# A change to a kernel

A Trainium2 kernel in raw Bass. Each change is traced through the code before it is run; then its result is given, and at the end why.

## The inputs

From the reference program:

~~~python
kernel_name = 'mk_vit_tower_postln_d2_tok_img1024_r4_203a34'
~~~

The reference program's inputs, by name, type and shape:

~~~text
x: float32 [4, 1, 512, 256]
L0_tok_w_qkv: float32 [768, 256]
L0_tok_b_qkv: float32 [768]
L0_tok_w_out: float32 [256, 256]
L0_tok_b_out: float32 [256]
L0_attn_wq: float32 [256, 256]
L0_attn_wk: float32 [256, 256]
L0_attn_wv: float32 [256, 256]
L0_attn_wg: float32 [256, 256]
L0_attn_wo: float32 [256, 256]
L0_ffn_router_weight: float32 [8, 256]
L0_ffn_router_bias: float32 [8]
L0_ffn_gate_up_proj: float32 [8, 256, 1024]
L0_ffn_gate_up_bias: float32 [8, 1024]
L0_ffn_down_proj: float32 [8, 512, 256]
L0_ffn_down_bias: float32 [8, 256]
L1_attn_Wq: float32 [256, 272]
L1_attn_bq: float32 [272]
L1_attn_Wk: float32 [256, 256]
L1_attn_bk: float32 [256]
L1_attn_Wv: float32 [256, 256]
L1_attn_bv: float32 [256]
L1_attn_Wo: float32 [256, 256]
L1_attn_bo: float32 [256]
L1_attn_qn_w: float32 [16]
L1_attn_kn_w: float32 [16]
L1_ffn_gate_w: float32 [8, 256]
L1_ffn_expert_bias: float32 [8]
L1_ffn_w_up: float32 [8, 352, 256]
L1_ffn_w_down: float32 [8, 256, 352]
L1_ffn_shared_w_up: float32 [352, 256]
L1_ffn_shared_w_down: float32 [256, 352]
~~~

## The kernel

This version passes the check below. Parts that the changes do not touch are left out, as marked.

~~~python
from contextlib import ExitStack
import numpy as np
import concourse.bass as bass
from concourse import mybir
F32 = mybir.dt.float32
BF16 = mybir.dt.bfloat16
I32 = mybir.dt.int32
U32 = mybir.dt.uint32
ALU = mybir.AluOpType
ACT = mybir.ActivationFunctionType
AX_X = mybir.AxisListType.X
P = 128
B = 4
S = 512
D = 256
H = 16
HD = D // H
KD = D // P
TT = S // P
NT = B * TT
HG = H // 4
Q_PART = (0, 0, 0, 1, 1, 2)
K_PART = (0, 1, 2, 0, 1, 0)
SK = HD * len(Q_PART)
E = 8
FI = 512
# ... lines 27 to 33 stand in the diff
RMS_EPS = 1e-6
class Chain:
    def __init__(self, eng, sem):
        self.eng, self.sem, self.n = eng, sem, 0
    def mark(self, ins):
        ins.then_inc(self.sem, 1)
# ... lines 40 to 55 left out
def attention_order(kind):
    softmax = kind != "ret"
    if kind == "tok":
        prepare = [(3, "qk", 0), (5, "qk", 2), (7, "qk", 1), (9, "qk", 3)]
    else:
        prepare = [(3, "turn_h", 0), (3, "turn_h", 1)] + [(4 + t, "rows", t) for t in range(TT)]
        if kind == "rms":
            prepare += [(5 + t, "square", t) for t in range(TT)] + [(8, "root", 0), (9, "norm", 0)]
        prepare += [(10 + i, "qk", f) for i, f in enumerate((0, 2, 1, 3))]
# ... lines 65 to 68 left out
    if kind != "tok":
# ... lines 70 to 73 left out
    items = [(what, 0, i) for _, what, i in prepare]
    if not softmax:
        items += [("values_in", 0, t) for t in range(TT)]
    for u in range(-lead, B * H):
# ... lines 78 to 80 left out
        if softmax and u + lead < B * H:
# ... lines 82 to 101 left out
        elif b + ahead < B:
            items += [(what, b + ahead, i) for at, what, i in prepare if at == h]
    items += [("values", B - 1, 2 * (HG - 1)), ("values", B - 1, 2 * HG - 1)]
    items += [(what, B - 2, i) for at, what, i in finish if at >= H]
    items += [(what, B - 1, i) for _, what, i in finish]
    return items
def attention(nc, kind, env, dram):
    tok, ret, rmsn = kind == "tok", kind == "ret", kind == "rms"
    softmax = not ret
    htok, ident = env["htok"], env["ident"]
    scratch = dram["scratch"]
    NW = {"tok": 768, "ret": 1024, "rms": 784}[kind]
    WV = NW - 512
    P_SLOTS = 6
    PCOLS = TT * S if softmax else TT * S - P * (1 + 2 + 3)
    order = attention_order(kind)
    ring_items = [x for x in order if x[0] in ("turn_h", "rows", "qk", "row_max", "turn_max", "values_in")]
    ring_at = {use: n for n, use in enumerate(ring_items)}
    out_uses = [x for x in order if x[0] in ("turn_o", "turn_back", "project_o", "turn_r", "route")]
    out_at = {use: n for n, use in enumerate(out_uses)}
# ... lines 122 to 126 left out
    with ExitStack() as ctx:
        def sb(name, shape, dt=F32):
            return ctx.enter_context(nc.sbuf_tensor(f"{kind}_{name}", shape, dt))
        def ps(name, shape, dt=F32):
            return ctx.enter_context(nc.psum_tensor(f"{kind}_{name}", shape, dt))
        sem = semaphores(nc, ctx, f"{kind}_")
        w_in = sb("w_in", [P, KD, NW])
        w_o = sb("w_o", [P, KD, D])
        loads = [(w_in[:, :, :], dram[f"{kind}_w_in"].rearrange("(k p) n -> p k n", p=P)),
                 (w_o[:, :, :], dram[f"{kind}_w_o"].rearrange("(k p) n -> p k n", p=P))]
        if softmax:
            bias_o = sb("bias_o", [P, D])
            loads.append((bias_o[:, :], dram[f"{kind}_b_o"].partition_broadcast(P)))
# ... lines 140 to 143 left out
        if tok:
            bias_qk = sb("bias_qk", [P, 4])
            bias_v = sb("bias_v", [P, D])
            loads += [(bias_qk[:, :], dram["tok_b_qk"]), (bias_v[:, :], dram["tok_b_v"].partition_broadcast(P))]
        if rmsn:
# ... lines 149 to 153 left out
            squares = sb("squares", [P, 2, S])
            gate = sb("gate", [P, 2, TT, H])
            graw = sb("graw", [P, H])
            loads += [(bias_in[:, :], dram["rms_b_in"].partition_broadcast(P)), (norm_w[:, :], dram["rms_norm_w"])]
        if ret:
# ... lines 159 to 161 left out
            gate = sb("gate", [P, 2, TT, D])
            xcos = sb("xcos", [P, S])
            xsin = sb("xsin", [P, S])
            loads += [(causal[:, :], dram["causal"]),
                      (cos[:, :, :, :].rearrange("p t a r -> p t (a r)"), dram["cos"].rearrange("(t p) r -> p t r", p=P)),
                      (sin[:, :, :, :].rearrange("p t a r -> p t (a r)"), dram["sin"].rearrange("(t p) r -> p t r", p=P))]
        if not tok:
            router = sb("router", [P, KD, E])
            loads.append((router[:, :, :], dram[f"{kind}_router"].rearrange("(k p) e -> p k e", p=P)))
# ... lines 171 to 174 left out
            rot = sb("rot", [P, TT, S])
        ht = sb("ht", [P, 2, KD, S])
        left = sb("left", [P, 2, S])
        parts = sb("parts", [P, 2, 3, S], BF16)
        qs = sb("qs", [SK + 3, 2, H, S], BF16)
        ks = sb("ks", [SK + 3, 2, H, S], BF16)
        v = sb("v", [P, TT, H, 32])
        prob = sb("prob", [P, P_SLOTS, PCOLS])
        ot = sb("ot", [P, HG, S])
        otok = sb("otok", [P, TT, D])
        ot2 = sb("ot2", [P, KD, S])
        ring = ps("ring", [P, 2, S])
        score = ps("score", [P, 2, 2, S])
        valps = ps("valps", [P, S])
        outps = ps("outps", [P, S])
# ... lines 190 to 251 left out
        block = ctx.enter_context(nc.Block())
        @block.sync
        def _(sp):
            for dst, src in loads:
                sp.dma_start(dst, src).then_inc(weights_in, 16)
            for hook in env.get(f"{kind}_dmas", ()):
                hook(sp)
            def load_x(b):
                if b >= 2:
                    sp.wait_ge(ring_filled, ring_at["values_in", b - 2, TT - 1] + 1)
                sp.dma_start(ht[:, b % 2, :, :],
                             dram["x"].rearrange("(k p) n -> p k n", p=P)[:, :, b * S:(b + 1) * S]).then_inc(x_in[b % 2], 16)
            def save_parts(b, f):
                n = nth["split", b, f]
                heads = slice(8 * (f % 2), 8 * (f % 2) + 8)
                sp.wait_ge(parts_ready, n + 1)
                for g, part in enumerate(K_PART if f // 2 else Q_PART):
                    sp.dma_start(scratch[b, f // 2, HD * g:HD * g + HD, heads, :].rearrange("d h n -> h d n"),
                                 parts[:, n % 2, part, :]).then_inc(parts_saved[n % 2], 16)
            def stack(b, f):
                n = nth["split", b, f]
                heads = slice(8 * (f % 2), 8 * (f % 2) + 8)
                sp.wait_ge(parts_saved[n % 2], 96 * (n // 2 + 1))
                if b >= 2:
                    sp.wait_ge(score_filled, 2 * (H * (b - 2) + 8 * (f % 2) + 8))
                sp.dma_start((ks if f // 2 else qs)[0:SK, b % 2, heads, :].rearrange("p h n -> p (h n)"),
                             scratch[b, f // 2, :, heads, :].rearrange("p h n -> p (h n)")
                             ).then_inc(stacked[2 * (b % 2) + f % 2], 16)
            def max_rows(b, i):
                sp.wait_ge(mparts_ready, 2 * b + i + 1)
                for j in range(3):
                    sp.dma_start(qs[SK + j:SK + j + 1, b % 2, 8 * i:8 * i + 8, :].rearrange("o h (t q) -> o (h t) q", q=P),
                                 mparts[:, j, :]).then_inc(maxrows_in[i], 16)
            late = []
            for what, b, i in order:
# ... lines 287 to 289 left out
                if what == "values_in" and tok and i == TT - 1 and b + 2 < B:
# ... lines 291 to 308 left out
        @block.gpsimd
        def _(pool):
# ... lines 311 to 317 left out
            for what, b, i in order:
# ... lines 319 to 346 left out
                if what == "values_in" and rmsn:
                    pool.wait_ge(gexp_ready, n + 1)
                    pool.tensor_scalar(gate[:, b % 2, i, :], gate[:, b % 2, i, :], 1.0, None,
                                       ALU.add).then_inc(gate_ready, 1)
                if what == "deviation":
                    t = TT * b
                    pool.wait_ge(stats_ready, t + TT)
                    chain.mark(pool.tensor_scalar(rstd[:, t:t + TT], mv[:, t:t + TT, 1], 1.0, LN_EPS,
                                                  ALU.mult, ALU.add))
# ... lines 356 to 358 left out
        @block.tensor
        def _(pe):
# ... lines 361 to 417 left out
            def scores(b, i):
# ... lines 419 to 439 left out
                else:
                    if hh:
                        pe.wait_ge(prob_ready, hh)
                    for j, (kt, qt, nq, at) in enumerate(OFF):
# ... lines 444 to 446 left out
            def values(b, i):
# ... lines 448 to 458 left out
                if softmax:
                    blocks = [(kt, 0, TT, S * kt) for kt in (2 * piece, 2 * piece + 1)]
                else:
                    off = [(kt, qt, nq, S + S * (j // 2) + at) for j, (kt, qt, nq, at) in enumerate(OFF)]
                    blocks = [off[0], DIAG[0], off[2]] if piece == 0 else [off[1]] + DIAG[1:]
                for n, (kt, qt, nq, at) in enumerate(blocks):
# ... lines 465 to 515 left out
        @block.scalar
        def _(act):
            act.wait_ge(weights_in, 16 * len(loads))
            for what, b, i in order:
# ... lines 520 to 526 left out
                if what == "square":
# ... lines 528 to 575 left out
                if what == "values_in" and ret:
# ... lines 577 to 584 left out
                    act.activation(gate[:, b % 2, i, :], src[:, D:2 * D], ACT.Silu).then_inc(gate_ready, 1)
                if what == "values_in" and rmsn:
# ... lines 587 to 589 left out
                    act.activation(gate[:, b % 2, i, :], graw[:, :], ACT.Exp, scale=-1.0).then_inc(gexp_ready, 1)
# ... lines 591 to 597 left out
        def _(dve):
# ... lines 599 to 604 left out
            for what, b, i in order:
                n = nth[what, b, i]
                if what == "rows":
# ... lines 608 to 613 left out
                    else:
# ... lines 615 to 619 left out
                        dve.tensor_tensor(quad(xsin[:, :]), quad(src), both(sin[:, i, :, :]),
                                          ALU.mult).then_inc(rows_ready, 1)
# ... lines 622 to 627 left out
                if what == "norm":
# ... lines 629 to 631 left out
                    for t in range(TT):
                        r = spread(rms[:, 1, t, :].rearrange("p (a o) -> p a o", o=1), [P, 32, HD])
                        dve.tensor_tensor(heads(rot[:, t, :]), heads(rot[:, t, :]), r, ALU.mult).then_inc(rot_ready, 1)
                if what == "qk":
# ... lines 636 to 643 left out
                    elif rmsn:
                        dve.scalar_tensor_tensor(out=left[:, n % 2, :], in0=src, scalar=norm_w[:, i // 2:i // 2 + 1],
                                                 in1=part0, op0=ALU.mult, op1=ALU.subtract).then_inc(left_ready, 1)
# ... lines 647 to 652 left out
                if what == "turn_max":
# ... lines 654 to 657 left out
                    dve.tensor_scalar(negm[:, 0, :], src[0:H * TT // 2, 0:P], -1.0, None, ALU.mult).then_inc(negm_ready, 1)
# ... lines 659 to 670 left out
                if what == "scores" and ret and i % 2 == 0:
# ... lines 672 to 676 left out
                    dve.tensor_tensor(prob[:, hh % P_SLOTS, 0:S].rearrange("p (t n) -> p t n", n=P),
                                      score[:, 0, 0, :].rearrange("p (t n) -> p t n", n=P),
                                      spread(causal[:, :].rearrange("p (t n) -> p t n", t=1), [P, TT, P]),
                                      ALU.mult).then_inc(prob_diag, 1)
                if what == "turn_o":
# ... lines 682 to 685 left out
                    if ret:
                        dve.wait_ge(gate_ready, n + 1)
                        dve.tensor_tensor(heads(otok[:, i, :]), o[:, :, 0:HD], heads(gate[:, b % 2, i, :]),
                                          ALU.mult).then_inc(otok_ready, 1)
                        continue
                    r = rden[:, i, :]
                    if rmsn:
                        dve.wait_ge(gate_ready, n + 1)
                        chain.mark(dve.tensor_tensor(r, o[:, :, HD], gate[:, b % 2, i, :], ALU.mult))
# ... lines 695 to 699 left out
                    dve.tensor_tensor(heads(otok[:, i, :]), o[:, :, 0:HD],
                                      spread(r.rearrange("p (h o) -> p h o", o=1), [P, H, HD]),
                                      ALU.mult).then_inc(otok_ready, 1)
# ... lines 703 to 722 left out
                if what == "layernorm":
                    t = TT * b
                    dve.wait_ge(rstd_ready, b + 1)
                    for n in range(t, t + TT):
                        dve.tensor_scalar(htok[:, n, :], htok[:, n, :], mv[:, n, 0:1], rstd[:, n:n + 1],
                                          ALU.subtract, ALU.mult).then_inc(normed, 1)
# ... lines 729 to 732 left out
def moe(nc, layer, env, dram):
    first = layer == 0
    htok, ident = env["htok"], env["ident"]
    rows_in, rows_out = dram[f"slots{layer}"], dram[f"results{layer}"]
    XT = F32 if first else BF16
    with ExitStack() as outer:
        def sbo(name, shape, dt=F32):
            return outer.enter_context(nc.sbuf_tensor(f"m{layer}_{name}", shape, dt))
# ... lines 741 to 751 left out
        with ExitStack() as ctx:
            def sb(name, shape, dt=F32):
                return ctx.enter_context(nc.sbuf_tensor(f"r{layer}_{name}", shape, dt))
            def ps(name, shape, dt=F32):
                return ctx.enter_context(nc.psum_tensor(f"r{layer}_{name}", shape, dt))
            sem = semaphores(nc, ctx, f"r{layer}_")
            rb = sb("rb", [P, E])
            iota = sb("iota", [P, NS])
            before = sb("before", [P, P])
# ... lines 761 to 784 left out
            places = ps("places", [P, S])
            counts = ps("counts", [P, S])[:, 0:E]
            sofar = sb("sofar", [P, 2, NT, E])
            loads = [(rb[:, :], dram[f"r{layer}_b"].partition_broadcast(P)),
                     (iota[:, :], dram["iota"].partition_broadcast(P)),
                     (before[:, :], dram["before"]),
                     (upto[:, :, :].rearrange("p a b -> p (a b)"), dram["upto"].partition_broadcast(P))]
            if first:
                late = [(w_gu[:, :, e, :], dram["m0_w_gu"][e].rearrange("(k p) n -> p k n", p=P)) for e in range(E)]
                late += [(w_dn[:, :, e, :], dram["m0_w_dn"][e].rearrange("(k p) n -> p k n", p=P)) for e in range(E)]
                late += [(b_gu[:, e, :], dram["m0_b_gu"][e].partition_broadcast(P)) for e in range(E)]
                late += [(b_dn[:, e, :], dram["m0_b_dn"][e].partition_broadcast(P)) for e in range(E)]
            else:
                hT = sb("hT", [P, KD, NT * P])
                turned = ps("turned", [P, 2, S])
# ... lines 800 to 802 left out
                hid = sb("hid", [P, 2, HIDP // P, S])
                scaled = sb("scaled", [P, NT, 2, D], BF16)
                shup = ps("shup", [P, 2, S])
                shdn = ps("shdn", [P, 2, S])
                late = [(s_up[:, :, :], dram["s_up"].rearrange("(k p) n -> p k n", p=P)),
                        (s_dn[:, :, :], dram["s_dn"].rearrange("(k p) n -> p k n", p=P))]
# ... lines 809 to 829 left out
            HC = HIDP // P
            block = ctx.enter_context(nc.Block())
            @block.sync
            def _(sp):
                for dst, src in loads:
                    sp.dma_start(dst, src).then_inc(loaded, 16)
                for dst, src in late:
                    sp.dma_start(dst, src).then_inc(weights_in, 16)
                if not first:
                    for i in range(2 * E):
                        e, up = i // 2, i % 2 == 0
                        if i >= 2:
                            sp.wait_ge(cast_done, i - 1)
                        n = KD * HIDP if up else HC * D
                        src = dram["m1_w_up" if up else "m1_w_dn"][e].rearrange("(k p) n -> p k n", p=P)
                        sp.dma_start(raw[:, i % 2, 0:n].rearrange("p (k n) -> p k n", k=KD if up else HC),
                                     src).then_inc(raw_in[i % 2], 16)
                else:
                    sp.wait_ge(weights_in, 16 * len(late))
            @block.tensor
            def _(pe):
# ... lines 851 to 859 left out
                def shared_up(b):
# ... lines 861 to 863 left out
                    for c in range(HC):
# ... lines 865 to 867 left out
                        for k in range(KD):
                            mm = pe.matmul(shup[:, u % 2, :], s_up[:, k, P * c:P * c + P],
                                           hT[:, k, S * b:S * b + S], start=(k == 0), stop=(k == KD - 1))
# ... lines 871 to 896 left out
                if not first:
                    for b in range(B):
                        if b + 1 < B:
                            shared_up(b + 1)
                        if b + 2 < B:
                            turn(b + 2)
                        shared_down(b)
            @block.scalar
            def _(act):
# ... lines 906 to 910 left out
                if not first:
                    def take(u):
                        act.wait_ge(turned_filled, u + 1)
                        b, k = u // KD, u % KD
                        act.activation(hT[:, k, S * b:S * b + S], turned[:, u % 2, :], ACT.Copy).then_inc(ht_ready, 1)
                    def cast(i):
                        e, up = i // 2, i % 2 == 0
                        n = KD * HIDP if up else HC * D
                        act.wait_ge(raw_in[i % 2], 16 * (i // 2 + 1))
                        dst = (w_up if up else w_dn)[:, e, :, :].rearrange("p k n -> p (k n)")
                        act.activation(dst, raw[:, i % 2, 0:n], ACT.Copy).then_inc(cast_done, 1)
                    def relu(b):
                        for c in range(HC):
                            act.wait_ge(up_filled, HC * b + c + 1)
                            if b >= 2 and c == 0:
                                act.wait_ge(dn_filled, 2 * (b - 1))
                            act.activation(hid[:, b % 2, c, :], shup[:, (HC * b + c) % 2, :],
                                           ACT.Relu).then_inc(relu_ready, 1)
                    take(0)
                    take(1)
                    for b in range(B):
                        relu(b)
                        if b + 1 < B:
# ... lines 934 to 937 left out
            @block.gpsimd
            def _(pool):
                pool.memset(ones[:, :], 1.0).then_inc(ones_set, 1)
                pool.wait_ge(slots_ready, 1)
                pool.wait_ge(*env["slots_cleared"][layer])
                for n in range(NT):
                    if not first:
                        pool.wait_ge(scaled_ready, n + 1)
                    for k in range(2):
                        src = htok[:, n, :] if first else scaled[:, n, k, :]
                        pool.indirect_dma_start(rows_in, bass.IndirectOffsetOnAxis(ap=slot[:, n, k:k + 1], axis=0),
                                                src, None).then_inc(sent, 16)
                pool.wait_ge(sent, 16 * 2 * NT)
            @block.vector
            def _(dve):
# ... lines 953 to 961 left out
                if first:
# ... lines 963 to 969 left out
                    then(dve.tensor_tensor(score[:, :, :], score[:, :, :], over_experts(total[:, :]), ALU.mult))
# ... lines 971 to 990 left out
                step, at = 1, 0
                while step < NT:
                    dve.tensor_copy(sofar[:, 1 - at, 0:step, :], sofar[:, at, 0:step, :])
                    then(dve.tensor_tensor(sofar[:, 1 - at, step:NT, :], sofar[:, at, step:NT, :],
                                           sofar[:, at, 0:NT - step, :], ALU.add))
                    step, at = 2 * step, 1 - at
                dve.tensor_copy(sofar[:, 1, :, :], sofar[:, 0, :, :]).then_inc(sofar_ready, 1)
                for k in range(2):
                    chain.mark(dve.tensor_tensor(prod[:, k, :, :], pick[:, k, :, :], score[:, :, :], ALU.mult))
# ... lines 1000 to 1007 left out
                then(dve.tensor_tensor(tri[:, :, :], upto[:, :, :],
                                       spread(tiles[:, :].rearrange("p (a b) -> p a b", a=1), [P, E, E]), ALU.mult))
                then(dve.tensor_reduce(upto_e[:, :], tri[:, :, :], AX_X, ALU.add))
                then(dve.tensor_tensor(base[:, :], upto_e[:, :], tiles[:, :], ALU.subtract))
                then(dve.tensor_scalar(base[:, :], base[:, :], float(P), None, ALU.mult))
                then(dve.tensor_tensor(place[:, :, :], places[:, 0:NT * E].rearrange("p (n e) -> p n e", e=E),
                                       over_tiles(base[:, :]), ALU.add))
                for k in range(2):
                    chain.mark(dve.tensor_tensor(prod[:, k, :, :], pick[:, k, :, :], place[:, :, :], ALU.mult))
# ... lines 1017 to 1021 left out
                if not first:
                    def square(b):
                        for u in range(HC * b, HC * b + HC):
                            dve.wait_ge(relu_ready, u + 1)
                            x = hid[:, b % 2, u % HC, :]
                            dve.tensor_tensor(x, x, x, ALU.mult).then_inc(hid_ready, 1)
                    def scale(n):
                        dve.tensor_scalar(scaled[:, n, 0, :], htok[:, n, :], weight[:, n, 0:1], None, ALU.mult)
                        dve.tensor_scalar(scaled[:, n, 1, :], htok[:, n, :], weight[:, n, 1:2], None,
                                          ALU.mult).then_inc(scaled_ready, 1)
# ... lines 1032 to 1038 left out
                    square(0)
# ... lines 1040 to 1044 left out
                if not first:
                    for b in range(B):
                        if b + 1 < B:
                            square(b + 1)
# ... lines 1049 to 1054 left out
        with ExitStack() as ctx:
            def sb(name, shape, dt=F32):
                return ctx.enter_context(nc.sbuf_tensor(f"t{layer}_{name}", shape, dt))
            def ps(name, shape, dt=F32):
                return ctx.enter_context(nc.psum_tensor(f"t{layer}_{name}", shape, dt))
            sem = semaphores(nc, ctx, f"t{layer}_")
# ... lines 1061 to 1063 left out
        with ExitStack() as ctx:
            def sb(name, shape, dt=F32):
                return ctx.enter_context(nc.sbuf_tensor(f"c{layer}_{name}", shape, dt))
            sem = semaphores(nc, ctx, f"c{layer}_")
# ... lines 1068 to 1081 left out
            block = ctx.enter_context(nc.Block())
            @block.gpsimd
            def _(pool):
                pool.memset(eps[:, :], LN_EPS).then_inc(eps_set, 1)
                for n in range(NT):
                    for k in range(2):
                        pool.indirect_dma_start(got[:, n, k, :], None, rows_out,
                                                bass.IndirectOffsetOnAxis(ap=slot[:, n, k:k + 1], axis=0)
                                                ).then_inc(fetched[n // GRP], 16)
            @block.scalar
            def _(act):
                act.wait_ge(eps_set, 1)
                for g in range(NT // GRP):
                    act.wait_ge(stats_ready, GRP * (g + 1))
                    act.activation(root[:, GRP * g:GRP * g + GRP], mv[:, GRP * g:GRP * g + GRP, 1], ACT.Sqrt,
                                   bias=eps[:, 0:1]).then_inc(root_ready, 1)
            @block.vector
            def _(dve):
                chain = Chain(dve, dve_step)
                def normalise(g):
                    dve.wait_ge(root_ready, g + 1)
                    chain.mark(dve.reciprocal(rstd[:, GRP * g:GRP * g + GRP], root[:, GRP * g:GRP * g + GRP]))
                    chain.wait()
                    for n in range(GRP * g, GRP * g + GRP):
                        dve.tensor_scalar(htok[:, n, :], htok[:, n, :], mv[:, n, 0:1], rstd[:, n:n + 1],
                                          ALU.subtract, ALU.mult).then_inc(normed, 1)
                for n in range(NT):
                    if n % GRP == 0:
                        dve.wait_ge(fetched[n // GRP], 16 * 2 * GRP)
                    y = htok[:, n, :]
                    for k in range(2):
                        if first:
                            chain.mark(dve.scalar_tensor_tensor(out=y, in0=got[:, n, k, :],
                                                                scalar=weight[:, n, k:k + 1], in1=y,
                                                                op0=ALU.mult, op1=ALU.add))
                        else:
                            chain.mark(dve.tensor_tensor(y, y, got[:, n, k, :], ALU.add))
                        chain.wait()
                    chain.mark(dve.bn_stats(stats[:, :], y))
                    chain.wait()
                    dve.bn_aggr(mv[:, n, :], stats[:, :]).then_inc(stats_ready, 1)
                    dve.wait_ge(stats_ready, n + 1)
                    if n % GRP == GRP - 1:
                        normalise(n // GRP)
            if not first:
                @block.sync
                def _(sp):
                    out = dram["out"].rearrange("(t p) d -> p t d", p=P)
                    for n in range(0, NT, 4):
                        sp.wait_ge(normed, n + 4)
                        sp.dma_start(out[:, n:n + 4, :], htok[:, n:n + 4, :]).then_inc(stored, 16)
                    sp.wait_ge(stored, 16 * (NT // 4))
def in_steps(eng, first, last, step, unroll=2):
    turns = (last - first) // unroll
    if turns > 1:
        with eng.Fori(0, turns) as i:
            for d in range(unroll):
                step(i * unroll + (first + d), (first + d) % unroll)
    else:
        turns = 0
    for j in range(first + unroll * turns, last):
        step(j, j % unroll)
def tiles_first(nc, env, sb, ps, sem, ctx, t):
# ... lines 1145 to 1173 left out
    y_filled = sem("y_filled")
    y_ready = sem("y_ready")
    y_saved = [sem(f"y_saved{i}") for i in range(2)]
    block = ctx.enter_context(nc.Block())
    def of_expert(eng, j):
        return eng.value_load(expert[0:1, bass.ds(j, 1)], min_val=0, max_val=E - 1)
    @block.sync
    def _(sp):
        def rows(ap, j):
            return ap[bass.ds(j * P, P), :]
        def load(j, q):
            sp.dma_start(xin[:, q, :], rows(t["rows_in"], j)).then_inc(x_in[q], 16)
        def step(j, q):
            sp.wait_ge(x_turned, j - 1)
# ... lines 1188 to 1196 stand in the diff
            pe.wait_ge(x_in[q], 8 * (j - q) + 16)
            if not early:
                pe.wait_ge(xT_ready, j)
            for k in range(KD):
                mm = pe.transpose(x_ps[:, k, :], xin[:, q, P * k:P * k + P], ident[:, :])
            mm.then_inc(x_turned, 1)
        def gate(j, q, early=False):
            e = of_expert(pe, j)
            pe.wait_ge(xT_ready, j + 1)
            if not early:
                pe.wait_ge(g_ready, j - 1)
            for k in range(KD):
                mm = pe.matmul(g_ps[:, q, :], xT[:, q, k, :],
                               t["w_gu"][:, k, bass.ds(e, 1), 0:FI].rearrange("p o n -> p (o n)"),
                               start=(k == 0), stop=(k == KD - 1))
            mm.then_inc(g_filled, 1)
            return e
        def up(j, q, e, early=False):
            if not early:
                pe.wait_ge(u_ready, j - 1)
            for k in range(KD):
                mm = pe.matmul(u_ps[:, q, :], xT[:, q, k, :],
                               t["w_gu"][:, k, bass.ds(e, 1), FI:2 * FI].rearrange("p o n -> p (o n)"),
                               start=(k == 0), stop=(k == KD - 1))
            mm.then_inc(u_filled, 1)
        def turn_a(j, q, early=False):
            pe.wait_ge(a_ready, j + 1)
            if not early:
                pe.wait_ge(aT_ready, j)
            for k in range(KF):
                mm = pe.transpose(a_ps[:, k, :], act_t[:, q, P * k:P * k + P], ident[:, :])
            mm.then_inc(a_turned, 1)
        def down(j, q, early=False):
            e = of_expert(pe, j)
            pe.wait_ge(aT_ready, j + 1)
            if not early:
                pe.wait_ge(y_ready, j)
            for k in range(KF):
                mm = pe.matmul(y_ps[:, 0:D], aT[:, q, k, :],
                               t["w_dn"][:, k, bass.ds(e, 1), :].rearrange("p o n -> p (o n)"),
                               start=(k == 0), stop=(k == KF - 1))
# ... lines 1238 to 1268 stand in the diff
            act.wait_ge(x_turned, j + 1)
            act.activation(xT[:, q, :, :], x_ps[:, 0:KD, :], ACT.Copy).then_inc(xT_ready, 1)
        def sigmoid(j, q):
            act.wait_ge(g_min, j + 1)
            act.activation(sig[:, q, :], g[:, q, :], ACT.Sigmoid, scale=1.702).then_inc(sig_ready, 1)
        def take_a(j, q):
            act.wait_ge(a_turned, j + 1)
            act.activation(aT[:, q, :, :], a_ps[:, :, :], ACT.Copy).then_inc(aT_ready, 1)
        def save(j, q):
# ... lines 1278 to 1308 stand in the diff
            e = of_expert(dve, j)
            dve.wait_ge(g_filled, j + 1)
            dve.tensor_tensor(g[:, q, :], g_ps[:, q, :],
                              t["b_gu"][:, bass.ds(e, 1), 0:FI].rearrange("p o n -> p (o n)"),
                              ALU.add).then_inc(g_ready, 1)
            dve.wait_ge(g_ready, j + 1)
            dve.tensor_scalar(g[:, q, :], g[:, q, :], LIMIT, None, ALU.min).then_inc(g_min, 1)
            dve.wait_ge(u_filled, j + 1)
            dve.tensor_tensor(u[:, q, :], u_ps[:, q, :],
                              t["b_gu"][:, bass.ds(e, 1), FI:2 * FI].rearrange("p o n -> p (o n)"),
                              ALU.add).then_inc(u_ready, 1)
            dve.wait_ge(u_ready, j + 1)
            dve.tensor_scalar(u[:, q, :], u[:, q, :], LIMIT, -LIMIT, ALU.min, ALU.max).then_inc(u_clip, 1)
            dve.wait_ge(u_clip, j + 1)
            dve.wait_ge(glu_ready, j + 1)
            if not early:
                dve.wait_ge(a_turned, j - 1)
            dve.scalar_tensor_tensor(out=act_t[:, q, :], in0=u[:, q, :], scalar=1.0, in1=sig[:, q, :],
                                     op0=ALU.add, op1=ALU.mult).then_inc(a_ready, 1)
        def result(j, q, early=False):
            e = of_expert(dve, j)
            dve.wait_ge(y_filled, j + 1)
            if not early:
                dve.wait_ge(y_saved[q], 8 * (j - q))
            dve.tensor_tensor(y[:, q, :], y_ps[:, 0:D],
                              t["b_dn"][:, bass.ds(e, 1), :].rearrange("p o n -> p (o n)"),
# ... lines 1335 to 1349 stand in the diff
    DEEP = 4
    xin = sb("xin", [P, DEEP, D], BF16)
    xT = sb("xT", [P, 2, KD, P], BF16)
    h = sb("h", [P, 2, HC, P], BF16)
    hsq = sb("hsq", [P, 2, HC, P], BF16)
    y = sb("y", [P, DEEP, D], BF16)
    x_ps = [ps(f"x_ps{i}", [P, 2 * S], BF16) for i in range(2)]
    h_ps = [ps(f"h_ps{i}", [P, 512]) for i in range(2)]
    y_ps = [ps(f"y_ps{i}", [P, 512]) for i in range(2)]
    x_in = [sem(f"x_in{i}") for i in range(DEEP)]
# ... lines 1360 to 1362 left out
    h_ready = sem("h_ready")
    hsq_ready = sem("hsq_ready")
    y_filled = sem("y_filled")
    y_ready = sem("y_ready")
    y_saved = [sem(f"y_saved{i}") for i in range(DEEP)]
    block = ctx.enter_context(nc.Block())
    @block.sync
    def _(sp):
        def rows(ap, j):
            return ap[bass.ds(j * P, P), :]
        def load(j, q):
            sp.dma_start(xin[:, q, :], rows(t["rows_in"], j)).then_inc(x_in[q], 16)
        def step(j, q):
            sp.wait_ge(x_turned, j - DEEP + 1)
# ... lines 1377 to 1385 stand in the diff
            pe.wait_ge(x_in[q], 16 // DEEP * (j - q) + 16)
            if not early:
                pe.wait_ge(xT_ready, j - 1)
            for k in range(KD):
                mm = pe.transpose(x_ps[q % 2][:, P * k:P * k + P], xin[:, q, P * k:P * k + P], ident[:, :])
            mm.then_inc(x_turned, 1)
        def up(j, q, early=False):
            e = pe.value_load(expert[0:1, bass.ds(j, 1)], min_val=0, max_val=E - 1)
            pe.wait_ge(xT_ready, j + 1)
            if not early:
                pe.wait_ge(h_ready, j - 1)
            for c in range(HC):
                for k in range(KD):
                    mm = pe.matmul(h_ps[q % 2][:, P * c:P * c + P],
                                   t["w_up"][:, bass.ds(e, 1), k, P * c:P * c + P].rearrange("p o n -> p (o n)"),
                                   xT[:, q % 2, k, :], start=(k == 0), stop=(k == KD - 1))
            mm.then_inc(h_filled, 1)
            return e
        def down(j, q, early=False):
            e = pe.value_load(expert[0:1, bass.ds(j, 1)], min_val=0, max_val=E - 1)
            pe.wait_ge(hsq_ready, j + 1)
            if not early:
                pe.wait_ge(y_ready, j - 1)
            for c in range(HC):
                mm = pe.matmul(y_ps[q % 2][:, 0:D], hsq[:, q % 2, c, :],
                               t["w_dn"][:, bass.ds(e, 1), c, :].rearrange("p o n -> p (o n)"),
                               start=(c == 0), stop=(c == HC - 1))
            mm.then_inc(y_filled, 1)
# ... lines 1414 to 1433 stand in the diff
            act.wait_ge(x_turned, j + 1)
            act.activation(xT[:, q % 2, :, :], x_ps[q % 2][:, 0:D].rearrange("p (k n) -> p k n", k=KD), ACT.Copy).then_inc(xT_ready, 1)
        def relu(j, q, early=False):
            act.wait_ge(h_filled, j + 1)
            if not early:
                act.wait_ge(hsq_ready, j - 1)
            act.activation(h[:, q % 2, :, :].rearrange("p c n -> p (c n)"), h_ps[q % 2][:, 0:HIDP],
                           ACT.Relu).then_inc(h_ready, 1)
        def save(j, q):
            act.wait_ge(y_ready, j + 1)
            act.dma_start(t["rows_out"][bass.ds(j * P, P), :], y[:, q, :]).then_inc(y_saved[q], 16)
# ... lines 1445 to 1480 stand in the diff
    gamma = 1.0 - 2.0 ** (-5.0 - np.arange(H))
    power = gamma[None, :] ** np.arange(S)[:, None]
    scale = np.concatenate([power, HD ** -0.5 / power], 1)
    return [(scale[:, :, None] * f(angle).astype(np.float32)[:, None, :]).astype(np.float32).reshape(S, 32 * 8)
            for f in (np.cos, np.sin)]
def vit_tower(nc, dram):
    with ExitStack() as ctx:
# ... lines 1488 to 1495 left out
        def clear_slots(sp):
            for layer, dt in ((0, F32), (1, BF16)):
                per = ZCOLS * (1 if layer == 0 else 2)
                flat = dram[f"slots{layer}"].rearrange("(p r) d -> p (r d)", p=P)
                src = zeros[:, :] if layer == 0 else zeros[:, :].bitcast(BF16)
                for c in range(NS * D // per):
                    sp.dma_start(flat[:, c * per:(c + 1) * per], src).then_inc(cleared[layer], 16)
        env = dict(htok=htok, logits=logits, ident=ident, ident_bf=ident_bf, ret_dmas=(clear_slots,),
                   slots_cleared=[(cleared[0], 16 * (NS * D // ZCOLS)), (cleared[1], 16 * (NS * D // (2 * ZCOLS)))])
        with nc.Block() as block:
            @block.sync
            def _(sp):
                sp.dma_start(ident[:, :], dram["ident"]).then_inc(tables_in, 16)
            @block.vector
            def _(dve):
                dve.memset(zeros[:, :], 0.0).then_inc(tables_cast, 1)
                dve.wait_ge(tables_in, 16)
                dve.tensor_copy(ident_bf[:, :], ident[:, :]).then_inc(tables_cast, 1)
        attention(nc, "tok", env, dram)
        attention(nc, "ret", env, dram)
        moe(nc, 0, env, dram)
        attention(nc, "rms", env, dram)
        moe(nc, 1, env, dram)
def kernel(**inputs):
# ... lines 1520 to 1531 left out
    arrays = {
        "x": I["x"].reshape(B * S, D).T,
# ... lines 1534 to 1565 left out
    nc = _bacc.Bacc("TRN2", target_bir_lowering=False, num_devices=1)
    arrays = {f"in_{k}": _np.ascontiguousarray(a) for k, a in arrays.items()}
    dram = {k[3:]: nc.dram_tensor(k, a.shape, _mybir.dt.from_np(a.dtype), kind="ExternalInput").ap()
            for k, a in arrays.items()}
    dram["out"] = nc.dram_tensor("out_0", (B * S, D), F32, kind="ExternalOutput").ap()
# ... lines 1571 to 1577 stand in the diff
~~~

## The check

Each version is built for the chip and then run in the instruction-level simulator with its race detector on. The run must end, and the outputs must be finite and agree with the reference within bounds. A version can fail by a data race, a semaphore race, a deadlock, NaN or inf, wrong values, a read of memory that it has not written, or a refusal by the build. The simulator fills memory that was never written with NaN and refuses most reads of bytes that still belong to an earlier tile.

## Change 1, to the kernel above

~~~diff
--- before.py
+++ after.py
@@ -27,7 +27,8 @@
 LIMIT = 7.0
 HID = 352
 HIDP = 384
-NS = 40
+NU = (2 * B * S + E * (P - 1)) // P
+NS = NU + NU % 2
 LEAD = 10
 ZCOLS = 1280
 LN_EPS = 1e-5
@@ -1188,9 +1189,9 @@
             load(j, q)
         load(0, 0)
         load(1, 1)
-        in_steps(sp, 2, NS, step)
-        for s in y_saved:
-            sp.wait_ge(s, 16 * (NS // 2))
+        in_steps(sp, 2, NU, step)
+        for q, s in enumerate(y_saved):
+            sp.wait_ge(s, 16 * len(range(q, NU, 2)))
     @block.tensor
     def _(pe):
         def turn_x(j, q, early=False):
@@ -1238,31 +1239,34 @@
             mm.then_inc(y_filled, 1)
         def step(j, q):
             e = gate(j + 1, 1 - q)
-            down(j - 1, 1 - q)
+            down(j - 2, q)
             up(j + 1, 1 - q, e)
-            turn_a(j, q)
+            turn_a(j - 1, 1 - q)
             turn_x(j + 2, q)
         turn_x(0, 0, True)
         turn_x(1, 1)
-        up(0, 0, gate(0, 0, True), True)
-        e = gate(1, 1, True)
-        up(1, 1, e, True)
-        turn_a(0, 0, True)
+        for j in (0, 1):
+            e = gate(j, j, True)
+            up(j, j, e, True)
         turn_x(2, 0)
-        for j in (1, 2):
+        for j in (1, 2, 3):
             e = gate(j + 1, 1 - j % 2)
-            down(j - 1, 1 - j % 2, j == 1)
+            if j > 1:
+                down(j - 2, j % 2, j == 2)
             up(j + 1, 1 - j % 2, e)
-            turn_a(j, j % 2)
+            turn_a(j - 1, 1 - j % 2, j == 1)
             turn_x(j + 2, j % 2)
-        in_steps(pe, 3, NS - 2, step)
-        e = gate(NS - 1, 1)
-        down(NS - 3, 1)
-        up(NS - 1, 1, e)
-        turn_a(NS - 2, 0)
-        down(NS - 2, 0)
-        turn_a(NS - 1, 1)
-        down(NS - 1, 1)
+        in_steps(pe, 4, NU - 2, step)
+        last = NU - 2
+        e = gate(last + 1, 1 - last % 2)
+        down(last - 2, last % 2)
+        up(last + 1, 1 - last % 2, e)
+        turn_a(last - 1, 1 - last % 2)
+        down(last - 1, 1 - last % 2)
+        turn_a(last, last % 2)
+        down(last, last % 2)
+        turn_a(last + 1, 1 - last % 2)
+        down(last + 1, 1 - last % 2)
     @block.scalar
     def _(act):
         def take_x(j, q):
@@ -1278,31 +1282,35 @@
             act.wait_ge(y_ready, j + 1)
             act.dma_start(t["rows_out"][bass.ds(j * P, P), :], y[:, q, :]).then_inc(y_saved[q], 16)
         def step(j, q):
+            take_a(j - 2, q)
             sigmoid(j, q)
-            take_a(j - 1, 1 - q)
             take_x(j + 1, 1 - q)
-            save(j - 3, 1 - q)
+            save(j - 4, q)
         take_x(0, 0)
         take_x(1, 1)
         sigmoid(0, 0)
         sigmoid(1, 1)
-        take_a(0, 0)
         take_x(2, 0)
-        sigmoid(2, 0)
-        take_a(1, 1)
-        take_x(3, 1)
-        in_steps(act, 3, NS - 1, step)
-        sigmoid(NS - 1, 1)
-        take_a(NS - 2, 0)
-        take_a(NS - 1, 1)
-        for j in range(NS - 4, NS):
+        for j in (2, 3):
+            take_a(j - 2, j % 2)
+            sigmoid(j, j % 2)
+            take_x(j + 1, 1 - j % 2)
+        in_steps(act, 4, NU - 1, step)
+        last = NU - 1
+        take_a(last - 2, last % 2)
+        sigmoid(last, last % 2)
+        save(last - 4, last % 2)
+        take_a(last - 1, 1 - last % 2)
+        save(last - 3, 1 - last % 2)
+        take_a(last, last % 2)
+        for j in range(last - 2, NU):
             save(j, j % 2)
     @block.gpsimd
     def _(pool):
         def step(j, q):
             pool.wait_ge(sig_ready, j + 1)
             pool.tensor_tensor(sig[:, q, :], sig[:, q, :], g[:, q, :], ALU.mult).then_inc(glu_ready, 1)
-        in_steps(pool, 0, NS, step)
+        in_steps(pool, 0, NU, step)
     @block.vector
     def _(dve):
         def hidden(j, q, early=False):
@@ -1335,15 +1343,16 @@
                               ALU.add).then_inc(y_ready, 1)
         def step(j, q):
             hidden(j, q)
-            result(j - 2, q)
+            result(j - 3, 1 - q)
         hidden(0, 0, True)
         hidden(1, 1, True)
-        for j in (2, 3):
+        hidden(2, 0)
+        for j in (3, 4):
             hidden(j, j % 2)
-            result(j - 2, j % 2, True)
-        in_steps(dve, 4, NS, step)
-        result(NS - 2, 0)
-        result(NS - 1, 1)
+            result(j - 3, 1 - j % 2, True)
+        in_steps(dve, 5, NU, step)
+        for j in range(NU - 3, NU):
+            result(j, j % 2)
 def tiles_second(nc, env, sb, ps, sem, ctx, t):
     expert, ident = t["expert"], env["ident_bf"]
     HC = HIDP // P
@@ -1377,9 +1386,9 @@
             load(j, q)
         for j in range(DEEP):
             load(j, j)
-        in_steps(sp, DEEP, NS, step, DEEP)
-        for s in y_saved:
-            sp.wait_ge(s, 16 * (NS // DEEP))
+        in_steps(sp, DEEP, NU, step, DEEP)
+        for q, s in enumerate(y_saved):
+            sp.wait_ge(s, 16 * len(range(q, NU, DEEP)))
     @block.tensor
     def _(pe):
         def turn_x(j, q, early=False):
@@ -1414,20 +1423,20 @@
         def step(j, q):
             turn_x(j + 2, (q + 2) % DEEP)
             up(j + 1, (q + 1) % DEEP)
-            down(j, q)
+            down(j - 1, (q - 1) % DEEP)
         turn_x(0, 0, True)
         turn_x(1, 1, True)
         up(0, 0, True)
         turn_x(2, 2)
         up(1, 1, True)
-        down(0, 0, True)
-        turn_x(3, 3)
-        up(2, 2)
-        down(1, 1, True)
-        in_steps(pe, 2, NS - 2, step, DEEP)
-        up(NS - 1, DEEP - 1)
-        down(NS - 2, DEEP - 2)
-        down(NS - 1, DEEP - 1)
+        for j in (1, 2):
+            turn_x(j + 2, (j + 2) % DEEP)
+            up(j + 1, j + 1)
+            down(j - 1, j - 1, True)
+        in_steps(pe, 3, NU - 2, step, DEEP)
+        up(NU - 1, (NU - 1) % DEEP)
+        for j in range(NU - 3, NU):
+            down(j, j % DEEP)
     @block.scalar
     def _(act):
         def take_x(j, q):
@@ -1445,36 +1454,41 @@
         def step(j, q):
             take_x(j, q)
             relu(j - 1, (q - 1) % DEEP)
-            save(j - 3, (q - 3) % DEEP)
+            save(j - 4, q)
         take_x(0, 0)
         take_x(1, 1)
         relu(0, 0, True)
         take_x(2, 2)
         relu(1, 1, True)
-        in_steps(act, 3, NS, step, DEEP)
-        relu(NS - 1, DEEP - 1)
-        for j in range(NS - 3, NS):
+        take_x(3, 3)
+        relu(2, 2)
+        in_steps(act, 4, NU, step, DEEP)
+        relu(NU - 1, (NU - 1) % DEEP)
+        for j in range(NU - 4, NU):
             save(j, j % DEEP)
-    @block.gpsimd
-    def _(pool):
-        def square(j, q, early=False):
-            pool.wait_ge(h_ready, j + 1)
-            if not early:
-                pool.wait_ge(y_filled, j - 1)
-            pool.tensor_tensor(hsq[:, q % 2, :, :], h[:, q % 2, :, :], h[:, q % 2, :, :], ALU.mult).then_inc(hsq_ready, 1)
-        square(0, 0, True)
-        square(1, 1, True)
-        in_steps(pool, 2, NS, square, DEEP)
     @block.vector
     def _(dve):
+        def square(j, q, early=False):
+            dve.wait_ge(h_ready, j + 1)
+            if not early:
+                dve.wait_ge(y_filled, j - 1)
+            x = h[:, q % 2, :, :]
+            dve.tensor_tensor(hsq[:, q % 2, :, :], x, x, ALU.mult).then_inc(hsq_ready, 1)
         def result(j, q, early=False):
             dve.wait_ge(y_filled, j + 1)
             if not early:
                 dve.wait_ge(y_saved[q], 16 // DEEP * (j - q))
             dve.tensor_copy(y[:, q, :], y_ps[q % 2][:, 0:D]).then_inc(y_ready, 1)
-        for j in range(DEEP):
-            result(j, j, True)
-        in_steps(dve, DEEP, NS, result, DEEP)
+        def step(j, q):
+            square(j, q)
+            result(j - 2, (q - 2) % DEEP)
+        for j in range(DEEP + 2):
+            square(j, j % DEEP, j < 2)
+            if j >= 2:
+                result(j - 2, j - 2, True)
+        in_steps(dve, DEEP + 2, NU, step, DEEP)
+        for j in (NU - 2, NU - 1):
+            result(j, j % DEEP)
 def rope_tables():
     inv = (1.0 / np.float32(10000.0) ** (np.arange(0, HD, 2, dtype=np.float32) / np.float32(HD))).astype(np.float32)
     angle = np.arange(S, dtype=np.float32)[:, None] * inv[None, :]
@@ -1571,7 +1585,7 @@
     dram["scratch"] = nc.dram_tensor("scratch", (B, 2, SK, H, S), BF16, kind="Internal").ap()
     for layer, dt in ((0, F32), (1, BF16)):
         dram[f"slots{layer}"] = nc.dram_tensor(f"slots{layer}", (NS * P, D), dt, kind="Internal").ap()
-        dram[f"results{layer}"] = nc.dram_tensor(f"results{layer}", (NS * P, D), dt, kind="Internal").ap()
+        dram[f"results{layer}"] = nc.dram_tensor(f"results{layer}", (NU * P, D), dt, kind="Internal").ap()
     vit_tower(nc, dram)
     r = _run(nc, [arrays], core_ids=[0])
     return r.results[0]["out_0"].reshape(B, S, D)
~~~

### Trace

1. The hunks, in order.
 - Constants: `NU` is new, and `NS = NU + NU % 2`.
 - `tiles_first` sync: trip count and final `y_saved` waits.
 - `tiles_first` PE: `down` and `turn_a` each run one tile later (`a_ps`, `aT`, `y_ps`, `act_t`; `aT_ready`, `y_ready`, `a_turned`).
 - `tiles_first` ACT: `take_a(j - 2)` comes first, and `save(j - 4, q)`.
 - `tiles_first` Pool: trip count. DVE: `result(j - 3, 1 - q)`.
 - `tiles_second` sync: counts. PE: `down(j - 1)`. ACT: `save(j - 4, q)`.
 - `tiles_second` Pool block removed; `square` moves to DVE (`h`, `hsq`, `hsq_ready`), interleaved with `result`.
 - `results` gets `NU * P` rows.

2. Constants. NU = (4096 + 8*127)//128 = 5112//128 = 39, so NS = 40 as before. Are 39 tiles enough? The 4096 routed rows in 8 groups, each padded to 128, need at most floor(5112/128) = 39 tiles. `slots` keeps 40, and `clear_slots` counts with NS, so its total is unchanged. `results` has 4992 rows; the last save is tile 38, rows 4864 to 4991. The slot arithmetic partly lies in left-out lines; a dense placement never exceeds tile 38.

3. `tiles_first` trip coverage by hand.
 - SP: loads 0, 1, then `in_steps(2, 39)`: 18 turns give 2..37, the tail is 38 with q=0.
 - PE: `in_steps(4, 37)`: 16 turns give 4..35, tail 36. Gates: 0, 1, then 2..4, then 5..37, then `gate(38, 0)`. Downs: 0, 1 in the prologue, 2..34 in steps, then 35, 36, 37, 38. `turn_a`: 0, 1, 2, then 3..35, then 36, 37, 38. `turn_x`: up to 38 in step 36.
 - ACT: `in_steps(4, 38)`: 17 turns, 4..37. `take_a` 0, 1, 2..35, 36, 37, 38; `take_x` ends at 38; saves 0..33, 34, 35, then 36..38.
 - DVE: 0..4, then 5..38 in 17 turns; results 0, 1, 2..35, 36..38.
 - Pool: 0..37 in 19 turns, then 38.
 Saves per semaphore are 20 even and 19 odd, matching `len(range(q, NU, 2))`, i.e. 320 and 304.

4. Slot parities. With last = 37 in PE, `down(35, 1)`, `turn_a(36, 0)`, `down(37, 1)`, `down(38, 0)` agree with j%2. DVE `result(j - 3, 1 - q)` at j=5 is `result(2, 0)`, waiting `y_saved[0]` >= 16, which `save(0)` supplies. Each slot matches.

5. Does `take_a(j)` overwrite `aT[q]` while `down(j-2)` still reads it? It waits `a_turned >= j + 1`; PE issues `down(j-2)` in step j and `turn_a(j)` in step j+1. The Trainium skill (TensorE: Matmul & The Clock Gate) states that matmuls start and complete in program order, so the increment covers that read. In the prologue `turn_a(2)` is at j=3 and `down(0)` at j=2; in the epilogue `turn_a(38)` follows `down(37)`. Covered.

6. Other reuse in the first layer.
 - `xT`: `turn_x(j+2)` follows `up(j+1)`, so `take_x(j+2)` comes after `up(j)`. Prologue `turn_x(2)` follows `up(0)` and `up(1)`.
 - `a_ps`: `turn_a` waits `aT_ready >= j`, early only for 0. `y_ps`: `down(j)` waits `y_ready >= j`, early only for 0, when nothing was read.
 - `act_t`: `hidden(j)` waits `a_turned >= j - 1`; `hidden(2, 0)` is not early and waits for 1.
 - `g`: DVE passed `glu_ready` of j-2 before it writes again. `sig`: `sigmoid(j)` waits `g_min(j)`, behind the reading instruction of j-2 on DVE's strict FIFO.
 No ordering wait has been lost here.

7. Can the later `down`/`result` close a cycle in the first layer? A middle step j=10:
 - PE: `gate(11)` needs `take_x(11)` (ACT step 10, after `take_a(8)` and `sigmoid(10)`). `take_a(8)` needs `turn_a(8)`, PE step 9; `sigmoid(10)` needs `gate(10)`, PE step 9.
 - `down(8)` needs `aT_ready` 9 and `y_ready` 8, i.e. `result(7)` in DVE step 10 after `hidden(10)`. `hidden(10)` needs `up(10)` (PE step 9), `glu(10)` and `a_turned >= 9` (`turn_a(8)`, PE step 9).
 - `result(7)` needs `down(7)` (PE step 9) and `save(5)` (ACT step 9), which needs `result(5)` (DVE step 8).
 Every edge leads to an earlier step or an already reachable one.

8. Prologue of the same. PE j=1: `gate(2)` needs `xT_ready` 3, and ACT issues `take_x(2)` before its first `take_a`. `turn_a(0)` needs `hidden(0)`. ACT `take_a(0)` then precedes `sigmoid(2)`, and `gate(2)` has run. PE j=2: `gate(3)` needs `take_x(3)`, after `sigmoid(2)`. PE j=3: `down(1)` needs `result(0)`, after `hidden(3)`, which needs `up(3)` and `turn_a(1)`, both PE j=2. At the end, `turn_a(38)` needs `hidden(38)`, which needs `turn_a(36)`, already issued. It drains.

9. `tiles_second` coverage. SP: 4..35 in 8 turns, then 36..38; final counts 10, 10, 10, 9 match the saves. PE: steps 3..34, tail 35, 36; `turn_x` ends at 38, `up` at 37 then `up(38, 2)`, downs 0, 1, 2..35, 36..38. ACT: steps 4..35, tail 36..38; `relu` 0..37 then 38; saves 0..34, 35..38. DVE: prologue squares 0..5 and results 0..3; steps 6..37, tail 38; results 4..36, then 37, 38. `result(4, 0)` waits `y_saved[0]` >= 16, from `save(0)` at ACT step 4.

10. Moving `square`. The operands `h`, `hsq` are BF16 SBUF with equal start partition, legal for the vector engine, a product without accumulation. The removed Pool block's waits were `h_ready` and `y_filled`; both come along. Reuse: `relu(j)` waits `hsq_ready >= j - 1`; `square(j)` waits `y_filled >= j - 1`; `down(j)` waits `hsq_ready >= j + 1`. `hsq_ready` now has DVE as its only incrementer. `xT`: `turn_x(j+2)` follows `up(j)`. `y_ps` and `h_ps` alternate behind `y_ready >= j - 1` and `h_ready >= j - 1`.

11. Does serialising `square` and `result` on DVE hang? At j=10, `square(10)` needs `relu(10)` (ACT step 11, after `save(6)` of ACT step 10, from `result(6)` in DVE step 8) and `down(8)` (PE step 9). `down(8)` needs `square(8)` and `result(6)`, both DVE step 8. `up(10)`, ahead of it, needs `take_x(10)` and `relu(8)`. Prologue: `square(2)` needs `down(0)`, which PE issues after `up(2)`; `up(2)` needs `relu(0)` only, and `relu(2)` needs `square(0)`. Acyclic.

12. The riskiest new access is `take_a` writing `aT[q]` with `down` delayed by a tile; `turn_a(j)` standing after `down(j-2)` on PE, with `a_turned >= j + 1`, closes it. The odd count 39 is handled in every tail. What remains is left-out code that might depend on `results` having NS rows. The forecast is that the version passes.

Verdict before the run: it passes the check (chance of passing: 88 in 100).

### Result

The version passed the check.

## Why change 1 passed

A near version deadlocked:

~~~text
DeadlockException: Deadlock detected!
simulate(): machine quiescent with 6 timeline(s) still parked — deadlock:
  Core 0: ACT waits for PE, PE waits for DVE, DVE waits for ACT.
  The program has branches, so an instruction said to be still to come may never run.
  Core 0: ACT is stuck at I-7097 (Activation, kernel.py:1280): t0_a_turned (Sem117) is 38 and must be >= 39. PE I-6975 (Matmult, kernel.py:1228) would add 1, but comes 12 instructions after I-13860, where PE is stuck.
[cut]
~~~

From that version to this one:

~~~diff
--- before.py
+++ after.py
@@ -1300,7 +1300,9 @@
         take_a(last - 2, last % 2)
         sigmoid(last, last % 2)
+        save(last - 4, last % 2)
         take_a(last - 1, 1 - last % 2)
+        save(last - 3, 1 - last % 2)
         take_a(last, last % 2)
-        for j in range(last - 4, NU):
+        for j in range(last - 2, NU):
             save(j, j % 2)
     @block.gpsimd
@@ -1584,5 +1586,5 @@
     for layer, dt in ((0, F32), (1, BF16)):
         dram[f"slots{layer}"] = nc.dram_tensor(f"slots{layer}", (NS * P, D), dt, kind="Internal").ap()
-        dram[f"results{layer}"] = nc.dram_tensor(f"results{layer}", (NS * P, D), dt, kind="Internal").ap()
+        dram[f"results{layer}"] = nc.dram_tensor(f"results{layer}", (NU * P, D), dt, kind="Internal").ap()
     vit_tower(nc, dram)
     r = _run(nc, [arrays], core_ids=[0])
~~~

The easiest place to break was the ACT tail in `tiles_first`. PE issues `down(37)` before `turn_a(38)`. `down(37)` waits `y_ready >= 37`, so it needs `result(36)`, which waits `y_saved[0] >= 8 * 36 = 288`: eighteen even saves, the last being `save(34)`. The loop ends with `save(33)`, so only seventeen even saves (272) are in by then. In the passing version, `save(last - 4, last % 2)` is `save(34)` and stands before `take_a(37)` and `take_a(38)`. It needs only `result(34)`, from DVE step 37.

In the near version all remaining saves, 34 to 38, came after `take_a(38)`. That gives the cycle ACT `take_a(38)`, PE `down(37)`, DVE `result(36)`, ACT `save(34)`. The message agrees: `t0_a_turned` is 38 and must be 39, and PE stands 12 instructions before the increment. It prints PE's place only as I-13860 and is cut, so `down(37)` and `result(36)` are likely, derived from the code.

The deciding rule comes from the code: each queue issues in order, so a save that frees a `y` slot must not stand behind an instruction that needs that slot's reuse. The earlier `save(35)` is not strictly needed: `result(37)` feeds `down(38)`, which follows `turn_a(38)`. The `results` size played no part in the stall.

On a chip. No chip run of this version is shown, and a pass in the simulator leaves that open.

The trace in hindsight. Step 7 decided it for the steady state, following `result(7)` back to `save(5)`. The tail was not traced that way: step 8 says "`turn_a(38)` needs `hidden(38)`" and "It drains", leaving out `down(37)` ahead of it on PE, hence `result(36)` and `save(34)`. The conclusion held, but its reason omits the edge the near version broke. Step 11 is false in "`up(2)` needs `relu(0)` only": `up` also waits `xT_ready >= 3`, from `take_x(2)`, which ACT issues before `relu(1)`, so no cycle follows. The other recounted trips, slots and totals (320 and 304; 10, 10, 10, 9) agree. Step 2 rested on left-out slot arithmetic; the passing result settles that doubt for the tested inputs.

To carry over. When a software pipeline's consumer stages are delayed by a tile, trace the epilogue's queue orders with every buffer-release wait, checking that each save or release is issued before any instruction on the same engine that transitively needs it.
